# A change to a kernel

A Trainium2 kernel in raw Bass. Each change is traced through the code before it is run; then its result is given, and at the end why.

## The inputs

From the reference program:

~~~python
kernel_name = 'mk_lm_tower_d1_tok_ids4096_r4_ade688'
~~~

The reference program's inputs, by name, type and shape:

~~~text
x: int32 [16, 512]
L0_tok_W: float32 [1024, 4100]
L0_tok_b: float32 [1024]
L0_attn_Win: float32 [128, 1024]
L0_attn_bin: float32 [128]
L0_attn_ln1_w: float32 [4, 128]
L0_attn_ln1_b: float32 [4, 128]
L0_attn_phz_re: float32 [4, 128]
L0_attn_phz_im: float32 [4, 128]
L0_attn_lc_re: float32 [4, 128]
L0_attn_lc_im: float32 [4, 128]
L0_attn_sc_lin: float32 [4, 128]
L0_attn_ln2_w: float32 [4, 128]
L0_attn_ln2_b: float32 [4, 128]
L0_attn_W1: float32 [4, 512, 128]
L0_attn_b1: float32 [4, 512]
L0_attn_W2: float32 [4, 128, 512]
L0_attn_b2: float32 [4, 128]
L0_attn_lnl_w: float32 [128]
L0_attn_lnl_b: float32 [128]
L0_attn_Wout: float32 [1024, 128]
L0_attn_bout: float32 [1024]
L0_ffn_W: float32 [1024, 1024]
L0_ffn_bias: float32 [1024]
L0_ffn_A: float32 [16, 16, 1024]
L0_ffn_Bf: float32 [16, 1024, 16]
L0_ffn_coeffs: float32 [16]
L0_ffn_scales: float32 [16]
~~~

## The kernel

This version passes the check below. Parts that the changes do not touch are left out, as marked.

~~~python
import concourse.bass as bass
from concourse import mybir
from contextlib import ExitStack
P = 128
ABSMAX = bass.bass_isa.ReduceOp.absmax
VOCAB, DIM, DFF, DEPTH = 1024, 128, 512, 4
NSEQ, SEQ = 16, 512
ORDER = 4
EXP = 16 * 16
TILES = NSEQ * SEQ // P
TPS = SEQ // P
STEPS = 2 * TPS
ROUNDS = NSEQ // 2
ROWS = ORDER * (VOCAB + 1)
HALF = ROWS // 2
WIDE = VOCAB + DIM
RING = 2 * STEPS
EPS = 1e-5
ZUP = 256.0
WUP = 4096.0
PCOLS = {}
_at = 0
# ... lines 23 to 27 left out
PWIDTH = _at
E, T = 0, 1
BEFORE_ROOT = {0: [(-1, 3)]}
GATHERS = [
# ... lines 32 to 39 left out
]
EARLY_TOKENS = [
    [[], []],
    [[], []],
    [[(0, 0)], [(1, 0), (2, 0), (3, 0), (0, 1)]],
    [[(1, 1)], [(2, 1), (3, 1), (0, 2), (1, 2)]],
    [[(2, 2)], [(3, 2), (0, 3), (1, 3), (2, 3), (3, 3)]],
    [[(4, 0)], [(5, 0), (6, 0), (7, 0), (4, 1), (5, 1)]],
    [[(6, 1)], [(7, 1), (4, 2), (5, 2), (6, 2), (4, 3), (5, 3)]],
    [[(7, 2)], [(6, 3), (7, 3)]],
]
STATS = [[-2, -1], [], [], [0], [1], [2], [3], [4, 5]]
STATS_FIRST = [[], [], [], [], [], [0, 1], [2, 3], [4, 5]]
HALVES = {0: ([], [], [0, 1, 2, 3]), 1: ([4, 5], [], [6, 7]), 2: ([8], [], [9, 10, 11]), 3: ([12], [], [13, 14, 15]), 4: ([16], [], [17])}
BLOCKS = {1: [2, 3], 2: [4, 5], 3: [6, 7], 4: [8]}
DIRECT = {(0, 5): [8, 9], (0, 6): [10, 11], (1, 0): [12, 13, 14, 15]}
COPY_ORDER = [(q, n) for q in (2, 3, 0, 1) for n in range(4)]
LORA = {5: ([], [], [0, 1]), 6: ([], [2], [3, 4]), 7: ([], [5], [6, 7])}
LORA_EARLY = {(0, 6): [0, 1], (0, 7): [3, 4], (1, 0): [6, 7]}
LORA_MID = {6: [2], 7: [5]}
LORA_ORDER = [1, 2, 3, 4, 5, 6, 7, 0]
def program(nc, idx, tok_wt, tok_w, cols, tok_b, win, bin_, w1t, w2t, woutt, bout, ffn_wt, ffn_bias,
            lora_a, lora_bt, out, ptab, comb_lo, comb_hi):
    f32, f16, bf16, i32 = mybir.dt.float32, mybir.dt.float16, mybir.dt.bfloat16, mybir.dt.int32
    u32 = mybir.dt.uint32
    ALU, ACT, AX = mybir.AluOpType, mybir.ActivationFunctionType, mybir.AxisListType
    HV = VOCAB // 2
    VC = VOCAB // P
    FC = DFF // P
    KC = EXP // P
    ctx = ExitStack()
    with ctx:
        def sb(name, shape, dt=f32):
            return ctx.enter_context(nc.sbuf_tensor(name, shape, dt))
        def pb(name, shape, dt=f32):
            return ctx.enter_context(nc.psum_tensor(name, shape, dt))
        def sem(name):
            return ctx.enter_context(nc.semaphore(name))
# ... lines 78 to 82 left out
        mhalf = sb("mhalf", [P, TPS])
# ... lines 84 to 93 left out
        sm = sb("sm", [P, 128])
        G = sb("G", [P, RING, WIDE])
# ... lines 96 to 102 left out
        fg = sb("fg", [P, FC, SEQ])
# ... lines 104 to 107 left out
        AR = sb("AR", [P, 3 * VOCAB])
# ... lines 109 to 114 left out
        mv = {n: sb("mv_" + n, [P, TPS, 2]) for n in "cfle"}
        ve = {n: sb("ve_" + n, [P, TPS]) for n in "cfle"}
        rs = {n: sb("rs_" + n, [P, TPS]) for n in "cfle"}
# ... lines 118 to 120 left out
        TC = pb("TC", [P, SEQ])
        TF = pb("TF", [P, SEQ])
        F1 = [pb("F1a", [P, SEQ]), pb("F1b", [P, SEQ])]
        FO = pb("FO", [P, VOCAB])
        FW = pb("FW", [P, VOCAB])
# ... lines 126 to 131 left out
        GT = [fg[:, n, :] for n in range(2)]
# ... lines 133 to 146 left out
        wsum = [FO, FW]
        def S(n, w=DEPTH):
            return sm[:, n:n + w]
        mag2, mag, rad, inv, cs1, sn1, t1, t2, t3, u0r, u0i = (S(4 * n) for n in range(11))
        cm, sm_ = S(44), S(48)
        wmax, wsc, wds = S(52, 3), S(56, 3), S(60, 3)
        bp4, lw = S(64, 1), S(66, 2)
        wmaxp = S(70, 3)
        stw, mvw = S(74, 12), S(86, 2)
        t4 = S(88)
        dmax, dmaxp, wpart = S(92, 3), S(96, 3), S(100, 4)
        bmax = S(104, 1)
        cm2, sm2 = S(108), S(112)
        def pcol(name, n=0, w=1):
            return par[:, PCOLS[name][0] + n:PCOLS[name][0] + n + w]
        s_par, s_idx, s_rows, s_win, s_w1, s_wo, s_w2, s_weff, s_lora, s_lb, s_bo = (
            sem(n) for n in ("par_in", "idx_in", "rows_in", "win_in", "w1_in", "wo_in", "w2_in",
                             "ffnw_in", "lora_in", "lora_b_in", "bout_in"))
        s_wblk = [[sem("wblk_in%d%d" % (b, n)) for n in range(2)] for b in range(2)]
        s_tb, s_bf, s_wt = sem("tok_b_in"), sem("ffn_bias_in"), sem("wblk_tail_in")
        s_cw = [sem("comb_rows_copied%d" % q) for q in range(ORDER)]
        s_mT, s_md, s_mo, s_mx = (sem(n) for n in ("max_turned", "max_diagonal", "max_spread", "max_known"))
        s_cp = [sem("comb_products_out0"), sem("comb_products_out1")]
        s_const = sem("consts")
        s_idx2 = sem("idx_offset")
# ... lines 172 to 180 left out
            "ptab_product", "ptab_evacuated", "ptab_turned", "ptab_rows"))
        s_ptd = [sem("ptab_out0"), sem("ptab_out1")]
        s_ptl = sem("ptab_out_last")
        s_b1m, s_bom, s_lom = sem("b1_product"), sem("bo_product"), sem("lora_product")
        s_lbs, s_lad, s_max = sem("lora_b_weighted"), sem("lora_added"), sem("wmax_part")
        s_hi, s_lo, s_whi, s_wlo = sem("w_hi"), sem("w_lo"), sem("dense_hi"), sem("dense_lo")
        s_fill = sem("g_filled")
        s_scaled = sem("w_scale")
        s_g = [sem("gathered_sum%d" % n) for n in range(STEPS)]
        s_gp = [sem("gathered_projected%d" % n) for n in range(STEPS)]
        s_dT, s_dc, s_dp, s_dg = sem("direct_turned"), sem("direct_copied"), sem("direct_product"), sem("direct_in_ring")
        s_one = sem("constant_rows")
        i_st, i_mv, i_ve, i_rs, i_h = (sem("in_" + n) for n in ("stats", "meanvar", "vareps", "rstd", "h"))
        c_st, c_mv, c_ve, c_rs, c_z, c_zT, c_x, c_rot, c_scan, c_prod, c_y, c_yT, c_h = (sem("conv_" + n) for n in (
            "stats", "meanvar", "vareps", "rstd", "z", "zT", "x", "rot", "scan", "prod", "y", "yT", "h"))
        f_st, f_mv, f_ve, f_rs, f_z, f_zT, f_zh, f_zl, f_f1, f_g, f_f2, f_y, f_yT, f_h = (sem("ffn_" + n) for n in (
            "stats", "meanvar", "vareps", "rstd", "z", "zT", "zh", "zl", "f1", "g", "f2", "y", "yT", "h"))
        l_nm = sem("last_shift")
        l_st, l_mv, l_ve, l_rs, l_z, l_zT, l_zh, l_zl = (sem("last_" + n) for n in (
            "stats", "meanvar", "vareps", "rstd", "z", "zT", "zh", "zl"))
        e_wo, e_h2, e_st, e_mv, e_ve, e_rs, e_z, e_zh, e_zl, e_T, e_mm, e_out = (sem("end_" + n) for n in (
            "wo", "h2", "stats", "meanvar", "vareps", "rstd", "z", "zh", "zl", "turned", "mm", "out"))
        s_out = [sem("out_dma0"), sem("out_dma1")]
        s_out_b = sem("out_dma_second_half")
        def after(eng, s, v):
            if not (isinstance(v, int) and v <= 0):
                eng.wait_ge(s, v)
        def held(eng, v):
            return v if isinstance(v, int) else eng.to_reg(v)
        class Round:
            def __init__(self, p):
                self.p, self.n = p, p
                self.layers = p < ROUNDS
                self.first = p == 0
            def ffn(self, k):
                return 0 <= STEPS * self.n + k - 1 < STEPS * ROUNDS
            def end(self, k):
                return self.n >= 1 and k < STEPS
            def end_mm(self, k):
                return 0 <= STEPS * (self.n - 1) + k - 1 < TILES
            def end_late(self, k):
                return 0 <= STEPS * (self.n - 1) + k - 2 < TILES
            def tiles(self, plan):
                got = [(STEPS * (self.n + 1) + j, q) for j, q in plan]
                return [(t, q) for t, q in got if t < TILES]
            def gathers(self, k, part):
                return [] if self.n == 0 else self.tiles(GATHERS[k][part])
            def gathers_before_root(self, k):
                return [] if self.n < 2 else self.tiles(BEFORE_ROOT.get(k, []))
            def early_tokens(self, k, part):
                return self.tiles(EARLY_TOKENS[k][part]) if self.n == 0 else []
            def direct(self, k):
                return DIRECT.get((self.n, k), [])
            def lora_early(self, k):
                return LORA_EARLY.get((self.n, k), [])
            def stats_at(self, k):
                if k >= STEPS:
                    return []
                plan = (STATS_FIRST if self.n == 0 else STATS)[k]
                return [t for t in (STEPS * (self.n + 1) + j for j in plan) if t < TILES]
            def last(self, k):
                return k < 2 and self.n >= 1
            def ffn_first(self, k):
                return k == 1 and self.n >= 1 and self.layers
            def at(self, table, k, part=None):
                got = table.get(k, ([], [], []) if part is not None else []) if self.first else []
                return got if part is None or not self.first else got[part]
            def steps(self):
                return STEPS + 2 if self.n == ROUNDS else STEPS
        def rounds(eng, body):
            for p in range(ROUNDS + 1):
                body(Round(p))
        block = ctx.enter_context(nc.Block())
        @block.sync
        def _(sp):
            tokv = tok_w.rearrange("(v p) j -> p v j", p=P)
            def block_in(b):
                for half in range(2):
                    if b >= 2:
                        sp.wait_ge(s_ptp, 2 * (b - 2) + half + 1)
                    sp.dma_start(wblk[b % 2][half], tokv[:, 4 * half:4 * half + 4, 512 * b:512 * b + 512]).then_inc(s_wblk[b % 2][half], 16)
# ... lines 262 to 270 left out
            def rows_out(b):
# ... lines 272 to 276 left out
                else:
# ... lines 278 to 284 left out
                    else:
                        sp.dma_start(comb_hi[512 * b - HALF:512 * b + 512 - HALF, VOCAB:WIDE].rearrange("(t p) d -> p t d", p=P), pt_rows[b % 2]).then_inc(s_cp[b % 2], 16)
            sp.wait_ge(s_g[STEPS - 1], 16)
            block_in(0)
            block_in(1)
# ... lines 290 to 318 left out
            def copy_rows(q, n):
                rows = slice((VOCAB + 1) * q + 256 * n, (VOCAB + 1) * q + (256 * n + 256 if n < 3 else VOCAB + 1))
                if q < 2:
                    sp.dma_start(comb_lo[rows, 0:VOCAB], tok_wt[rows, :]).then_inc(s_cw[q], 16)
                else:
                    sp.dma_start(comb_hi[rows.start - HALF:rows.stop - HALF, 0:VOCAB], tok_wt[rows, :]).then_inc(s_cw[q], 16)
            for q, n in COPY_ORDER:
                copy_rows(q, n)
            def body(r):
                for k in range(r.steps()):
                    if r.end_late(k) and r.n >= 2:
                        tau = STEPS * (r.p - 1) + k - 2
                        sp.wait_ge(e_out, 2 * tau + 2)
                        sp.dma_start(out[bass.ds(tau * P, P), HV:VOCAB], oh[:, :]).then_inc(s_out_b, 16)
                    if r.end_mm(k) and (r.n >= 2 or k == STEPS - 1):
                        tau = STEPS * (r.p - 1) + k - 1
                        sp.wait_ge(e_out, 2 * tau + 1)
                        sp.dma_start(out[bass.ds(tau * P, P), 0:HV], h2[(k - 1) % 2][:, 0:HV]).then_inc(s_out[(k - 1) % 2], 16)
# ... lines 337 to 348 left out
        def _(pool):
            nc.gpsimd.memset(ident[:, :], 0.0).then_inc(s_pl, 1)
            nc.gpsimd.memset(eps_t[:, :], EPS)
            nc.gpsimd.memset(lzn[:, :], 1.0)
            nc.gpsimd.memset(tokb_row[:, VOCAB:WIDE], 0.0).then_inc(s_one, 1)
            nc.gpsimd.memset(wmaxp, 0.0)
            nc.gpsimd.memset(mhalf[:, :], -0.5).then_inc(s_const, 1)
            pool.wait_ge(s_pl, 1)
            nc.gpsimd.affine_select(out=ident[:, :], in_=ident[:, :], compare_op=ALU.not_equal, fill=1.0, base=0,
                                    pattern=[[-1, P]], channel_multiplier=1).then_inc(s_const, 1)
            def gather(dst, table, rows, done):
                nc.gpsimd.indirect_dma_start(dst, None, table, bass.IndirectOffsetOnAxis(ap=rows.bitcast(u32), axis=0),
                                             compute_op=ALU.add).then_inc(done, 16)
            def tokens(t, q):
                if q == 0:
                    pool.wait_ge(s_fill, t + 1)
                after(pool, s_g[t % STEPS], 64 * (t // STEPS) + 16 * q)
                gather(G[:, t % RING, 0:VOCAB], tok_wt, idx_sb[:, t, q:q + 1], s_g[t % STEPS])
            def projected(t, q):
                last = ((q + 1) * (VOCAB + 1) - 1) // 512
                pool.wait_ge(s_ptd[0], 16 * min(last // 2 + 1, 4))
                pool.wait_ge(s_ptd[1], 16 * min((last + 1) // 2, 4))
                if last == 8:
                    pool.wait_ge(s_ptl, 16)
                if q == 0:
                    pool.wait_ge(s_fill, t + 1)
                after(pool, s_gp[t % STEPS], 16 * q)
                gather(G[:, t % RING, VOCAB:WIDE], ptab[0:(q + 1) * (VOCAB + 1), :], idx_sb[:, t, q:q + 1], s_gp[t % STEPS])
            def whole(t, q):
                if q == 0:
                    pool.wait_ge(s_fill, t + 1)
                for n in (0, 1) if q < 2 else (2, 3):
                    pool.wait_ge(s_cw[n], 64)
                pool.wait_ge(s_cp[0], 16 * 7)
                pool.wait_ge(s_cp[1], 16 * 4)
                if t < 3 * STEPS:
                    pool.wait_ge(s_gp[t % STEPS], 32)
                after(pool, s_g[t % STEPS], 64 * (t // STEPS) + 16 * q)
                if q < 2:
                    gather(G[:, t % RING, :], comb_lo, idx_sb[:, t, q:q + 1], s_g[t % STEPS])
                else:
                    gather(G[:, t % RING, :], comb_hi, idx_hi[:, t, q - 2:q - 1], s_g[t % STEPS])
            nc.gpsimd.memset(t4, 0.5).then_inc(s_pl, 1)
            pool.wait_ge(s_pl, 2)
            pool.wait_ge(s_dv, 1)
            nc.gpsimd.tensor_tensor(mag, mag2, t4, ALU.pow).then_inc(s_pmag, 1)
            pool.wait_ge(s_idx2, 6)
            def rstd(n, tiles, mvsem, vesem, rssem, v, at=0):
                q = slice(at, at + tiles)
                pool.wait_ge(mvsem, v + 1)
                nc.gpsimd.tensor_tensor(ve[n][:, q], mv[n][:, q, 1], eps_t[:, 0:tiles], ALU.add).then_inc(vesem, 1)
                pool.wait_ge(vesem, v + 1)
                nc.gpsimd.tensor_tensor(rs[n][:, q], ve[n][:, q], mhalf[:, 0:tiles], ALU.pow).then_inc(rssem, 1)
            for q in range(ORDER):
                for t in range(TPS):
                    tokens(t, q)
            for t in range(TPS, STEPS):
                tokens(t, 0)
            for t in range(TPS):
                rstd("i", 1, i_mv, i_ve, i_rs, t, t)
            for t in range(TPS, STEPS):
                tokens(t, 1)
            def body(r):
                p = r.p
                for k in range(STEPS):
                    def gathers(part):
                        for t, q in r.early_tokens(k, part):
                            tokens(t, q)
                        if part == T and r.n == 1:
                            for t, q in r.gathers(k, E):
                                if q < 2 and t >= 2 * STEPS:
                                    projected(t, q)
                        for t, q in r.gathers(k, part):
                            if t < 2 * STEPS:
                                continue
                            if t < 3 * STEPS and q < 2:
                                tokens(t, q)
                                if part == T:
                                    projected(t, q)
                            else:
                                whole(t, q)
                    if r.first and k == 1:
                        for t in range(TPS, STEPS):
                            rstd("i", 1, i_mv, i_ve, i_rs, t, t)
                    if k == 1:
                        for t in r.stats_at(0):
                            if t % STEPS == STEPS - 1:
                                rstd("i", 1, i_mv, i_ve, i_rs, t, t % STEPS)
                    if r.layers:
                        rstd("c", TPS, c_mv, c_ve, c_rs, STEPS * p + k)
                    if r.ffn(k) and not r.ffn_first(k) and not (r.first and k == 1):
                        rstd("f", TPS, f_mv, f_ve, f_rs, STEPS * p + k - 1)
                    if r.last(k):
                        rstd("l", TPS, l_mv, l_ve, l_rs, 2 * (p - 1) + k)
                    if r.first and k == 0:
                        for t in (4, 5):
                            tokens(t, 2)
                    gathers(E)
                    if r.layers:
                        u, L = STEPS * p + k, k // 2
                        pool.wait_ge(c_x, u + 1)
                        after(pool, c_y, u)
                        nc.gpsimd.tensor_tensor(cxc, cx, cosT[:, L, :], ALU.mult).then_inc(c_rot, 1)
                        nc.gpsimd.tensor_tensor(cxs, cx, sinT[:, L, :], ALU.mult).then_inc(c_rot, 1)
                    for t, q in r.gathers_before_root(k):
                        whole(t, q)
                    if r.end(k):
                        rstd("e", 1, e_mv, e_ve, e_rs, STEPS * (p - 1) + k)
                    if r.first and k == 0:
                        for t, q in ((6, 2), (7, 2), (4, 3), (5, 3)):
                            tokens(t, q)
                        rstd("f", TPS, f_mv, f_ve, f_rs, 0)
                        for t in (6, 7):
                            tokens(t, 3)
                    if r.ffn_first(k + 1) and k == 0:
                        rstd("f", TPS, f_mv, f_ve, f_rs, STEPS * p + k)
                    gathers(T)
                    for t in r.stats_at(k):
                        if not (k == 0 and t % STEPS == STEPS - 1):
                            rstd("i", 1, i_mv, i_ve, i_rs, t, t % STEPS)
            rounds(pool, body)
        @block.scalar
        def _(act):
            def fill(slot):
                nc.scalar.activation(G[:, slot, :], tokb_row[:, :], ACT.Copy).then_inc(s_fill, 1)
            act.wait_ge(s_tb, 16)
            act.wait_ge(s_one, 1)
            for t in range(TPS):
                fill(t)
            act.wait_ge(s_winp, 1)
            nc.scalar.activation(winT.rearrange("p v d -> p (v d)"), FO[:, :], ACT.Copy).then_inc(s_winT, 1)
            act.wait_ge(s_pmag, 1)
            nc.scalar.activation(rad, mag, ACT.Tanh).then_inc(s_rad, 1)
# ... lines 482 to 484 left out
            def direct_copied(first, last):
                for n in range(2 * first, 2 * last + 2):
                    act.wait_ge(s_dT, n + 1)
                    after(act, s_dp, n - 1)
                    nc.scalar.activation(GT[n % 2], F1[n % 2][:, :], ACT.Copy).then_inc(s_dc, 1)
            def high(dst, src, n):
                nc.scalar.activation(dst, src, ACT.Identity, scale=wsc[:, n:n + 1]).then_inc(s_hi, 1)
            def rows_copied(b):
                act.wait_ge(s_ptt, b + 1)
                if b >= 2:
                    act.wait_ge(s_ptd[b % 2], 16 * (b // 2))
                    act.wait_ge(s_cp[b % 2], 16 * (b // 2 + (2 if b in (6, 8) else 0)))
                w = ROWS - 8 * 512
                if b < 8:
                    nc.scalar.activation(pt_rows[b % 2].rearrange("p t d -> p (t d)"), FW[:, HV * (b % 2):HV * (b % 2) + HV], ACT.Copy).then_inc(s_ptr, 1)
                else:
                    nc.scalar.activation(pt_rows[0][0:w, 0, :], FW[0:w, 0:P], ACT.Copy).then_inc(s_ptr, 1)
            def table_block(b):
                n = 512 if b < 8 else ROWS - 8 * 512
                act.wait_ge(s_bp, 1)
                act.wait_ge(s_ptp, 2 * b + 2)
                if b >= 2:
                    act.wait_ge(s_ptt, b - 1)
                nc.scalar.activation(ptT[b % 2][:, 0:n], FO[:, HV * (b % 2):HV * (b % 2) + n], ACT.Identity, bias=bp4).then_inc(s_pte, 1)
                if b >= 1:
                    rows_copied(b - 1)
                if b == 8:
                    rows_copied(8)
            def weights_high():
                act.wait_ge(s_scaled, 1)
                high(w1h[:, :], w1f, 1)
                act.wait_ge(s_scaled, 2)
                high(woh[:, :], wof, 2)
            direct_copied(0, TPS - 1)
            def dense_high(i):
                act.wait_ge(s_lad, i + 1)
                act.wait_ge(s_scaled, 3)
                nc.scalar.activation(we[:, LORA_ORDER[i], 0, :], wsum[i % 2][:, :], ACT.Identity, scale=wsc[:, 0:1]).then_inc(s_whi, 1)
            def body(r):
                p = r.p
                for k in range(STEPS):
                    u, uf, tau, L, Lf = STEPS * p + k, STEPS * p + k - 1, STEPS * (p - 1) + k, k // 2, (k - 1) % STEPS // 2
                    def x_conv():
                        act.wait_ge(c_zT, u + 1)
                        after(act, c_yT, u)
                        nc.scalar.activation(cx, TC[:, :], ACT.Silu, bias=pcol("ln1_b", L), scale=pcol("ln1_w", L)).then_inc(c_x, 1)
                    if r.n == 1 and k >= 2:
                        act.wait_ge(e_out, 2 * (tau - 2) + 1)
# ... lines 533 to 539 left out
                    if r.ffn(k):
                        act.wait_ge(f_zT, uf + 1)
                        after(act, f_f1, 4 * uf)
                        nc.scalar.activation(fzh[:, :], TF[:, :], ACT.Copy, scale=ZUP).then_inc(f_zh, 1)
                    if r.ffn_first(k):
                        x_conv()
# ... lines 546 to 554 left out
                    def last_high():
                        act.wait_ge(l_zT, 2 * (p - 1) + k + 1)
                        if r.n >= 2:
                            act.wait_ge(e_wo, STEPS * (p - 2) + TPS * (k + 1))
                        nc.scalar.activation(lzh[k][:, :], TC[:, :], ACT.Copy, scale=ZUP).then_inc(l_zh, 1)
                    if r.last(k) and not r.ffn_first(k):
                        last_high()
                    def refill():
                        if r.end(k) and tau + RING < TILES:
                            act.wait_ge(e_h2, tau + 1)
                            fill(k + STEPS * ((p + 1) % 2))
                    if k >= 2:
                        refill()
                    if r.n == 1 and k >= 2:
                        act.wait_ge(e_out, 2 * (tau - 2) + 2)
                        nc.scalar.dma_start(out[bass.ds((tau - 2) * P, P), HV:VOCAB], oh[:, :]).then_inc(s_out_b, 16)
                    if r.ffn(k):
                        for c in range(FC):
                            if r.ffn_first(k) and c == 2:
                                last_high()
                            act.wait_ge(f_f1, 4 * uf + c + 1)
                            after(act, f_f2, uf)
                            nc.scalar.activation(fg[:, c, :], F1[c % 2][:, :], ACT.Silu, bias=b1p[:, FC * Lf + c:FC * Lf + c + 1],
                                                 scale=wds[:, 1:2]).then_inc(f_g, 1)
                    def end_high():
                        act.wait_ge(e_T, tau + 1)
                        after(act, e_mm, 2 * tau - 2)
                        nc.scalar.activation(ezT[k % 2][:, 0, :], FW[:, :], ACT.Copy, scale=ZUP).then_inc(e_zh, 1)
                    if r.end(k) and not (k == 0 or r.ffn_first(k)):
                        end_high()
                    if r.ffn(k):
                        act.wait_ge(f_f2, uf + 1)
                        after(act, f_yT, uf)
                        nc.scalar.activation(fy[:, :], TF[:, :], ACT.Identity, bias=pcol("b2", Lf)).then_inc(f_y, 1)
                    tiles = r.direct(k)
                    if tiles:
                        direct_copied(tiles[0], tiles[-1])
                        act.wait_ge(s_dp, 2 * tiles[-1] + 2)
                        nc.scalar.activation(G[:, tiles[0]:tiles[-1] + 1, VOCAB:WIDE], TC[:, 0:P * len(tiles)].rearrange("p (t d) -> p t d", d=P), ACT.Copy).then_inc(s_dg, 1)
                    if r.end(k) and (k == 0 or r.ffn_first(k)):
                        end_high()
                    if r.first and k == 1:
                        direct_copied(TPS, STEPS - 1)
                        x_conv()
                    for i in r.at(LORA_MID, k):
                        dense_high(i)
                    for b in r.at(BLOCKS, k):
                        table_block(b)
                    if r.first and k == 4:
                        act.wait_ge(s_ptp, 16)
                        for t in range(RING - TPS, RING):
                            fill(t)
                    if k < 2:
                        refill()
            rounds(act, body)
        @block.tensor
        def _(pe):
            mm = nc.tensor.matmul
            def turn(dst, src, n):
                for t in range(n):
                    last = nc.tensor.transpose(dst[:, P * t:P * t + P], src[:, P * t:P * t + P], ident[:, :])
                return last
            pe.wait_ge(s_const, 2)
            pe.wait_ge(s_winc, 1)
            turn(FO, win_sb, VC).then_inc(s_winp, 1)
            pe.wait_ge(s_winT, 1)
            pe.wait_ge(s_par, 16)
# ... lines 622 to 624 left out
            def bias_products():
                pe.wait_ge(s_w1, 16)
                for L in range(DEPTH):
                    for c in range(FC):
                        n = FC * L + c
                        last = mm(TF[:, n:n + 1], w1f[:, P * n:P * n + P], pcol("ln2_b", L), start=True, stop=True)
                last.then_inc(s_b1m, 1)
                pe.wait_ge(s_wo, 16)
                pe.wait_ge(s_dv, 3)
                for n in range(2):
                    last = mm(FW[:, n * HV:n * HV + HV], mix, wof[:, n * HV:n * HV + HV], start=True, stop=True)
                last.then_inc(s_bom, 1)
            def turn_block(b):
                pe.wait_ge(s_pte, b + 1)
                if b < 2:
                    pe.wait_ge(s_max, 2)
                else:
                    pe.wait_ge(s_ptr, b - 1)
                at = HV * (b % 2)
                if b < 8:
                    turn(FW[:, at:at + HV], ptT[b % 2], 4).then_inc(s_ptt, 1)
                else:
                    w = ROWS - 8 * 512
                    nc.tensor.transpose(FW[0:w, 0:P], ptT[0][:, 0:w], ident[:, :]).then_inc(s_ptt, 1)
# ... lines 649 to 666 left out
            def direct(s):
                pe.wait_ge(s_bp, 1)
                if s == 1:
                    pe.wait_ge(f_g, FC)
                    pe.wait_ge(c_h, 1)
                direct_tiles(range(TPS * s, TPS * s + TPS))
            def direct_tiles(tiles):
                for t, tile in enumerate(tiles):
                    pe.wait_ge(s_g[tile % STEPS], 64 * (tile // STEPS + 1))
                    for half in range(2):
                        n = 2 * tile + half
# ... lines 678 to 686 left out
            def turn_max(src):
                nc.tensor.transpose(F1[0][0:3, 0:P], src, ident[:, :]).then_inc(s_mT, 1)
            def spread_max(n):
                pe.wait_ge(s_md, n)
                mm(F1[1][:, 0:3], lzn[0:3, 0:P], dg[0:3, 0:3], start=True, stop=True).then_inc(s_mo, 1)
            bias_products()
            direct(0)
            def split3(dst, wh, wl, ah, al, start, stop):
                mm(dst, wh, ah, start=start, stop=False)
                mm(dst, wl, ah, start=False, stop=False)
                return mm(dst, wh, al, start=False, stop=stop)
# ... lines 698 to 731 left out
                    def z_conv():
                        pe.wait_ge(c_z, u + 1)
                        after(pe, c_h, u)
                        after(pe, s_dg, len([n for n in DIRECT if n < (r.n, k)]))
                        turn(TC, cz, TPS).then_inc(c_zT, 1)
                    def z_ffn():
                        pe.wait_ge(f_z, uf + 1)
                        after(pe, f_h, uf)
                        turn(TF, fz, TPS).then_inc(f_zT, 1)
                    def z_last():
                        v = 2 * (p - 1) + k
                        pe.wait_ge(l_z, v + 1)
                        if r.layers:
                            pe.wait_ge(c_x, u + 1)
                        elif k == 1:
                            pe.wait_ge(l_zl, v)
                        else:
                            pe.wait_ge(c_h, u)
                        turn(TC, lzn, TPS).then_inc(l_zT, 1)
# ... lines 751 to 768 left out
                    def up(c):
                        after(pe, f_g, 4 * uf + c - 1)
                        w = slice(DFF * Lf + P * c, DFF * Lf + P * c + P)
                        split3(F1[c % 2][:, :], w1h[:, w], w1l[:, w], fzh[:, :], fzl[:, :], True, True).then_inc(f_f1, 1)
                    def z_end():
                        pe.wait_ge(e_z, tau + 1)
                        turn(FW, ez, VC).then_inc(e_T, 1)
                    def down(c):
                        pe.wait_ge(f_g, 4 * uf + c + 1)
                        return mm(TF[:, :], w2[:, Lf, c, :], fg[:, c, :], start=c == 0, stop=c == FC - 1)
# ... lines 779 to 813 left out
                    def set_up(part):
                        for i in r.at(HALVES, k, part):
                            table_half(i)
                        for i in r.at(LORA, k, part):
                            lora(i)
# ... lines 819 to 872 left out
        def _(dve):
            V = nc.vector
            done = [0]
            def chain(ins):
                done[0] += 1
                ins.then_inc(s_lo_chain, 1)
                dve.wait_ge(s_lo_chain, done[0])
# ... lines 880 to 898 left out
            def weights_prepared():
                dve.wait_ge(s_b1m, 1)
                chain(V.tensor_tensor(b1p[:, :], TF[:, 0:DEPTH * FC], pcol("b1", 0, DEPTH * FC), ALU.add))
                for L in range(DEPTH):
                    chain(V.tensor_scalar(w1f[:, DFF * L:DFF * L + DFF], w1f[:, DFF * L:DFF * L + DFF], pcol("ln2_w", L), None, ALU.mult))
                V.tensor_reduce(wmaxp[:, 1:2], w1f, AX.X, ALU.max, apply_absolute_value=True).then_inc(s_max, 1)
                dve.wait_ge(s_bom, 1)
                dve.wait_ge(s_bo, 16)
                chain(V.scalar_tensor_tensor(out=wof, in0=bout_row, scalar=ident[:, 0:1], in1=FW[:, :], op0=ALU.mult, op1=ALU.add))
                V.tensor_reduce(wmaxp[:, 2:3], wof, AX.X, ALU.max, apply_absolute_value=True).then_inc(s_max, 1)
            def weights_low():
                dve.wait_ge(s_hi, 1)
                V.scalar_tensor_tensor(out=w1l[:, :], in0=w1f, scalar=wsc[:, 1:2], in1=w1h[:, :], op0=ALU.mult, op1=ALU.subtract).then_inc(s_lo, 1)
                dve.wait_ge(s_hi, 2)
                V.scalar_tensor_tensor(out=wol[:, :], in0=wof, scalar=wsc[:, 2:3], in1=woh[:, :], op0=ALU.mult, op1=ALU.subtract).then_inc(s_lo, 1)
            def largest_known(n, dst):
                dve.wait_ge(s_mT, n)
                chain(V.tensor_reduce(dg[0:3, 3:4], F1[0][0:3, 0:P], AX.X, ALU.max))
                V.tensor_scalar(dg[0:3, 0:3], ident[0:3, 0:3], dg[0:3, 3:4], None, ALU.mult).then_inc(s_md, 1)
                dve.wait_ge(s_mo, n)
                chain(V.tensor_copy(dst, F1[1][:, 0:3]))
                V.nop().then_inc(s_mx, 1)
            def scale(n):
                chain(V.tensor_scalar(wmax[:, n:n + 1], wmax[:, n:n + 1], 1e-30, None, ALU.max))
                chain(V.tensor_scalar(wds[:, n:n + 1], wmax[:, n:n + 1], 1.0 / (WUP * ZUP), None, ALU.mult))
                chain(V.reciprocal(wsc[:, n:n + 1], wmax[:, n:n + 1]))
                chain(V.tensor_scalar(wsc[:, n:n + 1], wsc[:, n:n + 1], WUP, None, ALU.mult))
                V.nop().then_inc(s_scaled, 1)
# ... lines 927 to 949 left out
            def doubled(m, c, s, lo, hi):
                c4 = c[:, lo:hi].rearrange("p (l o) -> p l o", o=1).to_broadcast([P, hi - lo, m])
                s4 = s[:, lo:hi].rearrange("p (l o) -> p l o", o=1).to_broadcast([P, hi - lo, m])
                C0, S0 = cosT[:, lo:hi, 0:m], sinT[:, lo:hi, 0:m]
                u, w = (a[:, 0:(hi - lo) * m].rearrange("p (l m) -> p l m", m=m) for a in (tmp if lo == 0 else tmp_late))
                chain(V.tensor_tensor(u, C0, c4, ALU.mult))
                chain(V.tensor_tensor(w, S0, s4, ALU.mult))
                chain(V.tensor_tensor(cosT[:, lo:hi, m:2 * m], u, w, ALU.subtract))
                chain(V.tensor_tensor(u, S0, c4, ALU.mult))
                chain(V.tensor_tensor(w, C0, s4, ALU.mult))
                chain(V.tensor_tensor(sinT[:, lo:hi, m:2 * m], u, w, ALU.add))
            def squared(c, s, c_out, s_out):
                chain(V.tensor_tensor(t1, c, c, ALU.mult))
                chain(V.tensor_tensor(t2, s, s, ALU.mult))
                chain(V.tensor_tensor(t3, c, s, ALU.mult))
                chain(V.tensor_tensor(cs1, t1, t2, ALU.subtract))
                chain(V.tensor_tensor(sn1, t1, t2, ALU.add))
                chain(V.tensor_scalar(sn1, sn1, -1.0, 2.0, ALU.mult, ALU.add))
                chain(V.tensor_tensor(c_out, cs1, sn1, ALU.mult))
                chain(V.scalar_tensor_tensor(out=s_out, in0=t3, scalar=2.0, in1=sn1, op0=ALU.mult, op1=ALU.mult))
# ... lines 970 to 994 left out
            def normalise(n, dst, hs):
                for t in range(TPS):
                    last = V.tensor_scalar(dst[:, P * t:P * t + P], hs(t), mv[n][:, t, 0:1], rs[n][:, t:t + 1],
                                           ALU.subtract, ALU.mult)
                return last
            def tile_stats(t):
                dve.wait_ge(s_g[t % STEPS], 64 * (t // STEPS + 1))
                n = t % STEPS
                for q in range(2):
                    last = V.bn_stats(st["i"][:, n, 6 * q:6 * q + 6], G[:, t % RING, q * HV:q * HV + HV])
                last.then_inc(i_st, 1)
                dve.wait_ge(s_const, 2)
                dve.wait_ge(i_st, t + 1)
                V.bn_aggr(mv["i"][:, n, :], st["i"][:, n, :]).then_inc(i_mv, 1)
            for t in range(TPS):
                tile_stats(t)
            def body(r):
                p = r.p
                for k in range(r.steps()):
# ... lines 1014 to 1017 left out
                    def stats_conv():
                        if k < 2:
                            dve.wait_ge(i_h, 2 * p + k + 1)
                        else:
                            dve.wait_ge(f_h, u - 1)
                        norm_stats("c", lambda t: hc[:, t, :], TPS, DIM, c_st, c_mv, u)
                    def stats_ffn(v=uf, hs=hf):
                        dve.wait_ge(c_h, v + 1)
                        norm_stats("f", lambda t: hs[:, t, :], TPS, DIM, f_st, f_mv, v)
                    def stats_last():
                        dve.wait_ge(f_h, u - 1)
                        norm_stats("l", lambda t: fy[:, P * t:P * t + P], TPS, DIM, l_st, l_mv, 2 * (p - 1) + k)
                    def z_conv():
                        dve.wait_ge(c_rs, u + 1)
                        after(dve, c_zT, u)
                        normalise("c", cz, lambda t: hc[:, t, :]).then_inc(c_z, 1)
                    def z_ffn():
                        dve.wait_ge(f_rs, uf + 1)
                        after(dve, f_zT, uf)
                        normalise("f", fz, lambda t: hf[:, t, :]).then_inc(f_z, 1)
                    def low_halves(f, l):
                        if f and ffn:
                            dve.wait_ge(f_zh, uf + 1)
                            after(dve, f_f1, 4 * uf)
                            V.scalar_tensor_tensor(out=fzl[:, :], in0=TF[:, :], scalar=ZUP, in1=fzh[:, :],
                                                   op0=ALU.mult, op1=ALU.subtract).then_inc(f_zl, 1)
                        if l and r.last(k):
                            dve.wait_ge(l_zh, 2 * (p - 1) + k + 1)
                            V.scalar_tensor_tensor(out=lzl[k][:, :], in0=TC[:, :], scalar=ZUP, in1=lzh[k][:, :],
                                                   op0=ALU.mult, op1=ALU.subtract).then_inc(l_zl, 1)
                    def ffn_sum():
                        dve.wait_ge(f_yT, uf + 1)
                        V.tensor_tensor(fy[:, :] if Lf == DEPTH - 1 else flat(hf), flat(hf), TF[:, :], ALU.add).then_inc(f_h, 1)
# ... lines 1051 to 1095 left out
                    def shift_last():
                        dve.wait_ge(l_rs, 2 * (p - 1) + k + 1)
                        V.scalar_tensor_tensor(out=nm[:, :], in0=mv["l"][:, :, 0], scalar=-1.0, in1=rs["l"][:, :],
                                               op0=ALU.mult, op1=ALU.mult).then_inc(l_nm, 1)
# ... lines 1100 to 1109 left out
                    def end_sum():
                        dve.wait_ge(e_wo, tau + 1)
                        if not (r.n == 1 and k < 2):
                            dve.wait_ge(s_out[k % 2], 16 * ((STEPS // 2) * (p - 1) + k // 2))
                            dve.wait_ge(e_out, 2 * tau - 2)
                        V.scalar_tensor_tensor(out=h2[k % 2], in0=FW[:, :], scalar=wds[:, 2:3], in1=G[:, tau % RING, 0:VOCAB],
                                               op0=ALU.mult, op1=ALU.add).then_inc(e_h2, 1)
                        dve.wait_ge(e_h2, tau + 1)
                        norm_stats("e", lambda t: h2[k % 2], 1, VOCAB, e_st, e_mv, tau)
                    def end_z():
                        dve.wait_ge(e_rs, tau + 1)
                        after(dve, e_T, tau)
                        V.tensor_scalar(ez[:, 1:VOCAB], h2[k % 2][:, 1:VOCAB], mv["e"][:, 0, 0:1], rs["e"][:, 0:1], ALU.subtract, ALU.mult).then_inc(e_z, 1)
                    def end_low():
                        dve.wait_ge(e_zh, tau + 1)
                        V.scalar_tensor_tensor(out=ezT[k % 2][:, 1, :], in0=FW[:, :], scalar=ZUP, in1=ezT[k % 2][:, 0, :],
                                               op0=ALU.mult, op1=ALU.subtract).then_inc(e_zl, 1)
                    def ones():
                        dve.wait_ge(s_lom, VC)
                        V.memset(ez[:, 0:1], 1.0).then_inc(s_dv, 1)
                    def scans():
                        rb = rad[:, L:L + 1].to_broadcast([P, SEQ])
                        for n, (src, dst, u0) in enumerate(((cxc, cur, u0r), (cxs, cui, u0i))):
                            dve.wait_ge(c_rot, 2 * u + n + 1)
                            V.tensor_tensor_scan(dst, rb, src, u0[:, L:L + 1], ALU.mult, ALU.add).then_inc(c_scan, 1)
                    def back():
                        for n, (src, dst, tab) in enumerate(((cur, cxc, cosT), (cui, cxs, sinT))):
                            dve.wait_ge(c_scan, 2 * u + n + 1)
                            V.scalar_tensor_tensor(out=dst, in0=src, scalar=pcol("sc_lin", L), in1=tab[:, L, :],
                                                   op0=ALU.mult, op1=ALU.mult).then_inc(c_prod, 1)
                        dve.wait_ge(c_prod, 2 * u + 2)
                        V.tensor_tensor(cy, cxc, cxs, ALU.add).then_inc(c_y, 1)
                    def lora_sum(i):
                        v, acc = LORA_ORDER[i], wsum[i % 2][:, :]
                        dve.wait_ge(s_weff, 16 * VC // 2)
                        dve.wait_ge(s_lom, i + 1)
                        if v > 0:
                            V.tensor_tensor(acc, weff[:, v, :], acc, ALU.add).then_inc(s_lad, 1)
                        else:
                            chain(V.tensor_tensor(acc, weff[:, 0, :], acc, ALU.add))
                            V.scalar_tensor_tensor(out=acc, in0=bias_row, scalar=ident[:, 0:1], in1=acc,
                                                   op0=ALU.mult, op1=ALU.add).then_inc(s_lad, 1)
                    def lora_low(i):
                        v, acc = LORA_ORDER[i], wsum[i % 2][:, :]
                        dve.wait_ge(s_whi, i + 1)
                        V.scalar_tensor_tensor(out=we[:, v, 1, :], in0=acc, scalar=wsc[:, 0:1], in1=we[:, v, 0, :],
                                               op0=ALU.mult, op1=ALU.subtract).then_inc(s_wlo, 1)
                    def largest_lora_b():
                        dve.wait_ge(s_lb, 16 * KC)
                        dve.wait_ge(s_bf, 16)
                        chain(V.tensor_reduce(bmax, bias_row, AX.X, ALU.max, apply_absolute_value=True))
                        for q in range(KC):
                            chain(V.tensor_scalar(lb[q], lb[q], lw[:, q:q + 1], None, ALU.mult))
                            chain(V.tensor_reduce(wpart[:, q:q + 1], lb[q], AX.X, ALU.max, apply_absolute_value=True))
                        chain(V.tensor_tensor(dmaxp[:, 2:3], wpart[:, 0:1], wpart[:, 1:2], ALU.max))
                    def largest_lora_a():
                        dve.wait_ge(s_lora, 16)
                        for q in range(KC):
                            chain(V.tensor_scalar(la[:, q, 1:VOCAB], la[:, q, 1:VOCAB], la[:, q, 0:1], None, ALU.subtract))
                            chain(V.memset(la[:, q, 0:1], 0.0))
                        V.nop().then_inc(s_lbs, 1)
                        chain(V.tensor_reduce(dmaxp[:, 1:2], la, AX.XY, ALU.max, apply_absolute_value=True))
                    def largest_dense(q):
                        dve.wait_ge(s_weff, 16 * (q + 1))
                        chain(V.tensor_reduce(wpart[:, q:q + 1], weff[:, 2 * q:2 * q + 2, :], AX.XY, ALU.max, apply_absolute_value=True))
                    def dense_scale():
                        chain(V.tensor_tensor(t1[:, 0:1], dmax[:, 1:2], dmax[:, 2:3], ALU.mult))
                        chain(V.tensor_scalar(t1[:, 0:1], t1[:, 0:1], float(EXP), None, ALU.mult))
                        chain(V.scalar_tensor_tensor(out=t1[:, 0:1], in0=dmax[:, 0:1], scalar=2.0, in1=t1[:, 0:1], op0=ALU.mult, op1=ALU.add))
                        chain(V.tensor_tensor(wmax[:, 0:1], t1[:, 0:1], bmax, ALU.max))
                        scale(0)
                    def out_half():
                        tp = tau - 1
                        dve.wait_ge(e_mm, 2 * tp + 1)
                        hb = h2[(k - 1) % 2][:, 0:HV]
                        V.scalar_tensor_tensor(out=hb, in0=FO[:, 0:HV], scalar=wds[:, 0:1], in1=hb, op0=ALU.mult, op1=ALU.add).then_inc(e_out, 1)
                    def conv_sum():
                        dve.wait_ge(c_yT, u + 1)
                        V.tensor_tensor(flat(hc), flat(hc), TC[:, :], ALU.add).then_inc(c_h, 1)
                    if end and k == 0:
                        for i in r.lora_early(k):
                            lora_sum(i)
                        low_halves(True, False)
                        for i in r.lora_early(k):
                            lora_low(i)
                        if r.n == 1:
                            ones()
                        if layers:
                            scans()
                        low_halves(False, True)
                        if layers:
                            back()
                        if r.end_mm(k):
                            out_half()
                        end_sum()
                        for t in r.stats_at(k)[:-1]:
                            tile_stats(t)
                        end_z()
                        if layers:
                            conv_sum()
                        if ffn:
                            ffn_sum()
                        if r.ffn_first(k + 1):
                            stats_ffn(u, hc)
                        for t in r.stats_at(k)[-1:]:
                            tile_stats(t)
                        end_low()
                    else:
                        if end:
                            end_sum()
                        if r.first and k in (2, 3):
                            doubled(SEQ // 2, cm2, sm2, k, k + 1)
                            V.nop().then_inc(s_turns, 1)
                        if r.first and k == 0:
                            weights_prepared()
                            largest_known(1, wmax)
                            scale(1)
                            scale(2)
# ... lines 1228 to 1232 left out
                        if not r.ffn_first(k):
                            low_halves(not (r.first and k == 1), True)
                        for i in r.lora_early(k):
                            lora_low(i)
                        if layers:
                            scans()
                        if end:
                            end_z()
                        if r.ffn_first(k):
                            low_halves(False, True)
                        if layers:
                            back()
                        for t in r.stats_at(k) if not r.first else []:
                            tile_stats(t)
                        if end:
                            end_low()
                        if r.end_mm(k):
                            out_half()
                        if layers:
                            conv_sum()
                        if r.first and k == 0:
                            stats_ffn(u, hc)
                            weights_low()
                        if r.first:
                            for t in r.stats_at(k):
                                tile_stats(t)
# ... lines 1259 to 1272 left out
def kernel(x, L0_tok_W, L0_tok_b, L0_attn_Win, L0_attn_bin, L0_attn_ln1_w, L0_attn_ln1_b, L0_attn_phz_re,
# ... lines 1274 to 1306 left out
    args = [nc.dram_tensor(n, v.shape, mybir.dt.from_np(v.dtype), kind="ExternalInput").ap() for n, v in arrays.items()]
    out = nc.dram_tensor("out", (NSEQ * SEQ, VOCAB), mybir.dt.float32, kind="ExternalOutput").ap()
    ptab = nc.dram_tensor("ptab", (ROWS, DIM), mybir.dt.float32, kind="Internal").ap()
    comb_lo = nc.dram_tensor("comb_lo", (HALF, WIDE), mybir.dt.float32, kind="Internal").ap()
    comb_hi = nc.dram_tensor("comb_hi", (HALF, WIDE), mybir.dt.float32, kind="Internal").ap()
# ... lines 1312 to 1315 left out
~~~

## The check

Each version is built for the chip and then run in the instruction-level simulator with its race detector on. The run must end, and the outputs must be finite and agree with the reference within bounds. A version can fail by a data race, a semaphore race, a deadlock, NaN or inf, wrong values, a read of memory that it has not written, or a refusal by the build. The simulator fills memory that was never written with NaN and refuses most reads of bytes that still belong to an earlier tile. The race detector takes semaphore waits and drains, with what follows from them, as order. Queue order serves between TensorE's matmuls and transposes, except in the row-tile case below; on another engine it does not order a compute instruction's write after an earlier compute instruction's read, whatever the distance. It also counts as data races, when nothing orders them, two engines on one PSUM bank and 32-partition quadrant, reads included; two matmuls from different row tiles of one tiling mode into one bank and quadrant; and two Pool instructions in which different Q7 cores both read or both write the same 16 partitions, the cores being counted from each operand's start partition. A wait on an engine's compute instruction covers its earlier compute instructions. Most reads of SBUF or PSUM bytes last written under another tensor's name are refused, padding included.

## Change 1, to the kernel above

~~~diff
--- before.py
+++ after.py
@@ -156,6 +156,7 @@
         t4 = S(88)
         dmax, dmaxp, wpart = S(92, 3), S(96, 3), S(100, 4)
         bmax = S(104, 1)
+        ssum, junk = S(118, STEPS), S(126, 1)
         cm2, sm2 = S(108), S(112)
         def pcol(name, n=0, w=1):
             return par[:, PCOLS[name][0] + n:PCOLS[name][0] + n + w]
@@ -190,6 +191,7 @@
         s_gp = [sem("gathered_projected%d" % n) for n in range(STEPS)]
         s_dT, s_dc, s_dp, s_dg = sem("direct_turned"), sem("direct_copied"), sem("direct_product"), sem("direct_in_ring")
         s_one = sem("constant_rows")
+        i_m = sem("in_mean")
         i_st, i_mv, i_ve, i_rs, i_h = (sem("in_" + n) for n in ("stats", "meanvar", "vareps", "rstd", "h"))
         c_st, c_mv, c_ve, c_rs, c_z, c_zT, c_x, c_rot, c_scan, c_prod, c_y, c_yT, c_h = (sem("conv_" + n) for n in (
             "stats", "meanvar", "vareps", "rstd", "z", "zT", "x", "rot", "scan", "prod", "y", "yT", "h"))
@@ -399,6 +401,15 @@
                 nc.gpsimd.tensor_tensor(ve[n][:, q], mv[n][:, q, 1], eps_t[:, 0:tiles], ALU.add).then_inc(vesem, 1)
                 pool.wait_ge(vesem, v + 1)
                 nc.gpsimd.tensor_tensor(rs[n][:, q], ve[n][:, q], mhalf[:, 0:tiles], ALU.pow).then_inc(rssem, 1)
+            def rstd_tile(t):
+                n = t % STEPS
+                if t < 2 * STEPS:
+                    rstd("i", 1, i_mv, i_ve, i_rs, t, n)
+                    return
+                pool.wait_ge(i_mv, t + 1)
+                nc.gpsimd.tensor_scalar(ve["i"][:, n:n + 1], mv["i"][:, n, 1:2], 1.0 / VOCAB, EPS, ALU.mult, ALU.add).then_inc(i_ve, 1)
+                pool.wait_ge(i_ve, t + 1)
+                nc.gpsimd.tensor_tensor(rs["i"][:, n:n + 1], ve["i"][:, n:n + 1], mhalf[:, 0:1], ALU.pow).then_inc(i_rs, 1)
             for q in range(ORDER):
                 for t in range(TPS):
                     tokens(t, q)
@@ -433,7 +444,7 @@
                     if k == 1:
                         for t in r.stats_at(0):
                             if t % STEPS == STEPS - 1:
-                                rstd("i", 1, i_mv, i_ve, i_rs, t, t % STEPS)
+                                rstd_tile(t)
                     if r.layers:
                         rstd("c", TPS, c_mv, c_ve, c_rs, STEPS * p + k)
                     if r.ffn(k) and not r.ffn_first(k) and not (r.first and k == 1):
@@ -465,7 +476,7 @@
                     gathers(T)
                     for t in r.stats_at(k):
                         if not (k == 0 and t % STEPS == STEPS - 1):
-                            rstd("i", 1, i_mv, i_ve, i_rs, t, t % STEPS)
+                            rstd_tile(t)
             rounds(pool, body)
         @block.scalar
         def _(act):
@@ -516,6 +527,15 @@
                 act.wait_ge(s_scaled, 2)
                 high(woh[:, :], wof, 2)
             direct_copied(0, TPS - 1)
+            def tile_stats(t):
+                n = t % STEPS
+                act.wait_ge(s_g[n], 64 * (t // STEPS + 1))
+                act.wait_ge(i_rs, t)
+                row = G[:, t % RING, 0:VOCAB]
+                spill = junk.to_broadcast([P, VOCAB])
+                nc.scalar.activation(spill, row, ACT.Copy, scale=-1.0 / VOCAB, accum_out=ssum[:, n:n + 1]).then_inc(i_m, 1)
+                act.wait_ge(i_m, t - 2 * STEPS + 1)
+                nc.scalar.activation(spill, row, ACT.Square, bias=ssum[:, n:n + 1], accum_out=mv["i"][:, n, 1:2]).then_inc(i_mv, 1)
             def dense_high(i):
                 act.wait_ge(s_lad, i + 1)
                 act.wait_ge(s_scaled, 3)
@@ -570,6 +590,12 @@
                         nc.scalar.dma_start(out[bass.ds((tau - 2) * P, P), HV:VOCAB], oh[:, :]).then_inc(s_out_b, 16)
                     if r.ffn(k):
                         for c in range(FC):
+                            if c == 0 and k == STEPS - 1:
+                                for t in r.stats_at(k)[:-1] if r.n >= 1 else []:
+                                    tile_stats(t)
+                            if c == 3 and k == 0:
+                                for t in r.stats_at(k)[:-1] if r.n >= 1 else []:
+                                    tile_stats(t)
                             if r.ffn_first(k) and c == 2:
                                 last_high()
                             act.wait_ge(f_f1, 4 * uf + c + 1)
@@ -606,6 +632,8 @@
                             fill(t)
                     if k < 2:
                         refill()
+                    for t in r.stats_at(k)[-1:] if r.n >= 1 else []:
+                        tile_stats(t)
             rounds(act, body)
         @block.tensor
         def _(pe):
@@ -1202,8 +1230,6 @@
                         if r.end_mm(k):
                             out_half()
                         end_sum()
-                        for t in r.stats_at(k)[:-1]:
-                            tile_stats(t)
                         end_z()
                         if layers:
                             conv_sum()
@@ -1211,8 +1237,6 @@
                             ffn_sum()
                         if r.ffn_first(k + 1):
                             stats_ffn(u, hc)
-                        for t in r.stats_at(k)[-1:]:
-                            tile_stats(t)
                         end_low()
                     else:
                         if end:
@@ -1242,8 +1266,6 @@
                             low_halves(False, True)
                         if layers:
                             back()
-                        for t in r.stats_at(k) if not r.first else []:
-                            tile_stats(t)
                         if end:
                             end_low()
                         if r.end_mm(k):
~~~

### Trace

1. Hunks in order.
- `ssum, junk = S(118, STEPS), S(126, 1)`: columns 118..125 and 126 of `sm` ([P, 128]).
- New semaphore `i_m`.
- Pool gets `rstd_tile(t)`: for t < 16 the old `rstd`, otherwise `tensor_scalar` with 1/VOCAB and EPS, then pow. It touches `mv["i"]`, `ve["i"]`, `rs["i"]`, `i_mv`, `i_ve`, `i_rs`.
- Two Pool calls of `rstd("i", ...)` become `rstd_tile(t)`.
- ScalarE gets `tile_stats(t)`: a Copy that accumulates into `ssum[:, n]` and increments `i_m`, then a Square that accumulates into `mv["i"][:, n, 1]` and increments `i_mv`.
- ScalarE calls it inside the `FC` loop (k = 7 at c = 0, k = 0 at c = 3) for all but the last tile, and at the end of the step for the last tile, when `r.n >= 1`.
- DVE loses `tile_stats` in the `end and k == 0` branch (two places), and in the else branch for rounds other than the first.

2. Columns of `sm`. `cm2` is 108..111, `sm2` is 112..115, and `bmax` is inside 104..107. 118..126 overlap none of the printed names, and 127 is the last column. No overlap.

3. Which tiles go to which engine? Constants: STEPS = 8, TPS = 4, RING = 16, TILES = 64. `stats_at` gives 8*(n+1)+j.
- n = 0 uses `STATS_FIRST`: k = 5 gives 8, 9; k = 6 gives 10, 11; k = 7 gives 12, 13. These stay on DVE under `if r.first`.
- n = 1, k = 0 uses `STATS[0] = [-2, -1]`: tiles 14 and 15. k = 3 gives 16, k = 4 gives 17, k = 5 gives 18, k = 6 gives 19, k = 7 gives 20, 21.
- n = 7, k = 0 gives 62, 63, and the others are at least 64. n = 8 gives none.

So ScalarE's first tile is 14, not 16. The removed DVE calls were the only printed ones for 14 and 15 in round 1.

4. The count of `i_m`. Each ScalarE tile increments it once, at its Copy. The Square is guarded by `act.wait_ge(i_m, t - 2 * STEPS + 1)`.
- t = 14: after its Copy completes `i_m` is 1. The wait asks for -1.
- t = 15: it becomes 2. The wait asks for 0.
- t = 16: it becomes 3. The wait asks for 1, met since tile 14.
- t = 17: it becomes 4, and the wait asks for 2.
- t = 63: it becomes 50, and the wait asks for 48.

Every wait is two short, so it never covers its own tile's Copy.

5. Does anything else order Square's read of the bias after the Copy? Between them stand only `.then_inc(i_m, 1)` and that wait. The earlier `act.wait_ge(i_rs, t)` is before the Copy and says nothing about its completion. Square reads `bias=ssum[:, n:n + 1]`, which Copy writes as its accumulator output. The Trainium skill's Vector engine page measured, on trn2, a ScalarE accumulator output used as the next op's scale operand read stale when no semaphore stands between. A bias is the same kind of [P, 1] operand, and the check takes waits and drains as order. This read after write is unordered for tile 14 and for all the later ones. `junk` is also written by both instructions with nothing between.

6. Could the wait of -1 stop the build? `after` skips values at or below 0, but this line calls `wait_ge` directly. What the builder does with a negative immediate is not printed. It stays as a risk.

7. Value of `rs` for 14 and 15. ScalarE puts the sum of (x - mean)^2 over 1024 elements in `mv["i"][:, n, 1]`. `rstd_tile(14)` takes `if t < 2 * STEPS` and runs `rstd`, which adds EPS with no 1/VOCAB. The result is 1/sqrt(1024*var), 32 times too small. That is a second fault, certain in value, and it reaches outputs only if the run goes on. For t ≥ 16 the scaling `1.0 / VOCAB, EPS` is right.

8. The mean column `mv["i"][:, n, 0]` is no longer written from tile 14 on. The name `s_winc` hints at a centred `win_sb`, which would not need the mean.

9. Deadlock over `act.wait_ge(i_rs, t)`. Tile 14 needs `i_rs` = 14, that is tiles 0..13; Pool does 12 and 13 at the end of n = 0, k = 7. Tile 15 needs 15: Pool does tile 14 at the end of n = 1, k = 0, after `rstd("f", ...)` for u = 8, which needs `stats_ffn(u, hc)` on DVE. That comes after `conv_sum` and `ffn_sum`, fed by ScalarE's `f_y` that precedes the end-of-step call. `refill` and `end_high` also precede `tile_stats(15)`. Tile 15's own rstd sits at Pool's k = 1 and waits for `i_mv` 16, which ScalarE posts at the end of k = 0. No cycle in the printed lines.

10. Reuse of `ssum[:, n]` and `mv["i"][:, n, 1]`: tile t overwrites those of t - 8. `act.wait_ge(i_rs, t)` covers Pool's reads for tiles up to t - 1, and those Pool ops waited for the Square through `i_mv`. The gather is covered by `s_g[n]` at 64*(t//8+1). For tile 14 that is 128 on `s_g[6]`, as DVE used. Later `whole` gathers include the same columns. Ordered.

11. Operands: ScalarE reads and writes SBUF, the bias is a [P, 1] pointer, and the output is `junk` with step 0. The Trainium skill says nothing against a repeated output element on ScalarE. Pool's `tensor_scalar` works on SBUF only.

12. Weighing. The unordered pair of step 5 is met at tile 14's Square, before Pool turns the wrong sum into `rs` in step 7. It recurs for every ScalarE tile, and no schedule supplies an order. The race report would therefore be expected ahead of the value mismatch. A refusal of the negative wait is the main alternative. The forecast is a data race on `ssum`.

Verdict before the run: it fails with a data race (chance of passing: 3 in 100).

### Result

The version was refused by the build.

~~~text
AssertionError: Activation output 0 (sm): the access pattern [[128, 128], [0, 1024]] ([step, count] pairs, steps in elements) names some elements more than once. No semaphore wait can go between two writes of one instruction, and bass does not define which of them stays (an accumulating DMA loses additions). Name each element once, or split the instruction into several, each waiting for the one before to complete.
  line 637, in _: rounds(act, body)
  line 254, in rounds: body(Round(p))
  line 598, in body: tile_stats(t)
  line 536, in tile_stats: nc.scalar.activation(spill, row, ACT.Copy, scale=-1.0 / VOCAB, accum_out=ssum[:, n:n + 1]).then_inc(i_m, 1)
~~~

## Trying a fix

Step 11 was wrong: `spill = junk.to_broadcast([P, VOCAB])` is the output [[128, 128], [0, 1024]], column 126 of `sm` named 1024 times per partition, and the build refuses it at tile 14's Copy. The repair needs 1024 distinct, free elements. `fg` has 2048 and costs no space: PE's reads are over once `f_f2` is waited for, so c = 0 and the step's end suit. At c = 3 three quarters are live, so that call moves to the end. After the call at c = 0, a wait on `i_mv` or an explicit drain must then precede the next Silu into `fg`. Steps 4 and 7 also need mending: `i_m` reaches t - 13 at tile t's Copy, and the unscaled `rstd` may serve only t below 14.

~~~diff
--- before.py
+++ after.py
@@ -157,5 +157,5 @@
         dmax, dmaxp, wpart = S(92, 3), S(96, 3), S(100, 4)
         bmax = S(104, 1)
-        ssum, junk = S(118, STEPS), S(126, 1)
+        ssum = S(118, STEPS)
         cm2, sm2 = S(108), S(112)
         def pcol(name, n=0, w=1):
@@ -404,5 +404,5 @@
             def rstd_tile(t):
                 n = t % STEPS
-                if t < 2 * STEPS:
+                if t < 2 * STEPS - 2:
                     rstd("i", 1, i_mv, i_ve, i_rs, t, n)
                     return
@@ -533,8 +533,9 @@
                 act.wait_ge(i_rs, t)
                 row = G[:, t % RING, 0:VOCAB]
-                spill = junk.to_broadcast([P, VOCAB])
+                spill = fg[:, 0:2, :].rearrange("p c s -> p (c s)")
                 nc.scalar.activation(spill, row, ACT.Copy, scale=-1.0 / VOCAB, accum_out=ssum[:, n:n + 1]).then_inc(i_m, 1)
-                act.wait_ge(i_m, t - 2 * STEPS + 1)
+                act.wait_ge(i_m, t - 2 * STEPS + 3)
                 nc.scalar.activation(spill, row, ACT.Square, bias=ssum[:, n:n + 1], accum_out=mv["i"][:, n, 1:2]).then_inc(i_mv, 1)
+                act.wait_ge(i_mv, t + 1)
             def dense_high(i):
                 act.wait_ge(s_lad, i + 1)
@@ -594,7 +595,4 @@
                                 for t in r.stats_at(k)[:-1] if r.n >= 1 else []:
                                     tile_stats(t)
-                            if c == 3 and k == 0:
-                                for t in r.stats_at(k)[:-1] if r.n >= 1 else []:
-                                    tile_stats(t)
                             if r.ffn_first(k) and c == 2:
                                 last_high()
@@ -633,5 +631,5 @@
                     if k < 2:
                         refill()
-                    for t in r.stats_at(k)[-1:] if r.n >= 1 else []:
+                    for t in r.stats_at(k)[0 if k == 0 else -1:] if r.n >= 1 else []:
                         tile_stats(t)
             rounds(act, body)
~~~

Each output element is now named once, and waits order Copy, Square and the next Silu over `fg`. Tile 15 waits at the end of k = 0 for Pool's tile 14, which needs only earlier ScalarE work, so no cycle is expected. The main risk is the unwritten mean column, should a left-out line read it; `s_winc` suggests a centred weight that makes it needless. A left-out reader that relied on DVE's own statistics for order is a smaller risk. Chance of passing: 77 in 100.

The patched version passed the check.

The run confirms the distinct output and the set of mends together; none was tested alone, including the wait on `i_mv`, and the patched version was not run on a chip. The repeated write is really gone. Tile 14's earlier place is given up, and at a step's end the wait stands earlier than the next Silu needs. "needs only earlier ScalarE work" leaves DVE out: Pool's tile 14 also follows DVE's `stats_ffn`, as step 9 says. The conclusion stands, since the run ended. "PE's reads are over once `f_f2` is waited for" does not hold for tile 14's place: in round 1 at k = 0, `direct_copied` refills `GT`, which is `fg[:, 0:2, :]`, after that wait, and there `act.wait_ge(s_dp, 2 * tiles[-1] + 2)` is what covers PE's reads. The lines that post `f_f2` and `s_dp` are left out, so the choice of `fg` rests on them and on the run.

## Why change 1 failed

The rule that decides the case comes from the build's message: one instruction's output must name each element once, because no semaphore wait can go between two writes of one instruction. The Square took the same `spill` and would have met the same rule. Before the change, statistics on DVE went through `bn_stats` and `bn_aggr`, whose results all had places of their own, so no output had to be thrown away.

The trace in hindsight. Step 11 closed a suspicion on the absence of a rule. The Trainium skill's page on DMA does forbid a destination that names an element more than once within one DMA, for the same reason as the message, but it states that for DMAs. Step 5 noticed `junk` only as something that two instructions share.

Step 12 ranked the race on `ssum` first and named only the negative wait as a possible refusal, although a build comes before any race report. The arithmetic of steps 4 and 7 holds against the printed code, and the patched version mends both, but neither fault was run by itself. Step 6 remains untested: the refusal came at the Copy, before the first such wait. Step 8's worry did not show: the patched version passed without writing the mean column from tile 14 on.

To carry over. When a change throws away an engine's main result and keeps only `accum_out`, check that the discard operand names as many distinct elements as are written, and that those elements are free at that moment. A step-0 broadcast along the free dimension can serve as a source, as VectorE's `to_broadcast` inputs in this kernel show, but as the output of a compute instruction this build refuses it, like any such output pattern that names an element more than once.
